# A change to a kernel

A Trainium2 kernel in raw Bass. Each change is traced through the code before it is run; then its result is given, and at the end why.

## The inputs

The reference program's inputs, by name, type and shape:

~~~text
x: float32 [8, 256, 128]
ctx_1024: float32 [8, 64, 128]
mask_BxSxS2_bk0: bool [8, 256, 64]
L0_xattn_ln1_g: float32 [128]
L0_xattn_ln1_b: float32 [128]
L0_xattn_ln2_g: float32 [128]
L0_xattn_ln2_b: float32 [128]
L0_xattn_ln3_g: float32 [128]
L0_xattn_ln3_b: float32 [128]
L0_xattn_a1_wq: float32 [128, 128]
L0_xattn_a1_wk: float32 [128, 128]
L0_xattn_a1_wv: float32 [128, 128]
L0_xattn_a1_wo: float32 [128, 128]
L0_xattn_a1_bo: float32 [128]
L0_xattn_a2_wq: float32 [128, 128]
L0_xattn_a2_wk: float32 [128, 128]
L0_xattn_a2_wv: float32 [128, 128]
L0_xattn_a2_wo: float32 [128, 128]
L0_xattn_a2_bo: float32 [128]
L0_xattn_ff_w1: float32 [128, 1024]
L0_xattn_ff_b1: float32 [1024]
L0_xattn_ff_w2: float32 [512, 128]
L0_xattn_ff_b2: float32 [128]
L0_xattn_d_q1: float32 [1]
L0_xattn_d_k1: float32 [1]
L0_xattn_d_v1: float32 [1]
L0_xattn_d_w1: float32 [1]
L0_xattn_d_q2: float32 [1]
L0_xattn_d_k2: float32 [1]
L0_xattn_d_v2: float32 [1]
L0_xattn_d_w2: float32 [1]
L1_xattn_qn_w: float32 [128]
L1_xattn_qn_b: float32 [128]
L1_xattn_cn_w: float32 [128]
L1_xattn_cn_b: float32 [128]
L1_xattn_n2_w: float32 [128]
L1_xattn_n2_b: float32 [128]
L1_xattn_q_w: float32 [128, 128]
L1_xattn_kv_w: float32 [128, 256]
L1_xattn_proj_w: float32 [128, 128]
L1_xattn_proj_b: float32 [128]
L1_xattn_fc1_w: float32 [128, 512]
L1_xattn_fc1_b: float32 [512]
L1_xattn_fc2_w: float32 [512, 128]
L1_xattn_fc2_b: float32 [128]
L2_xattn_W_qkv: float32 [384, 128]
L2_xattn_b_qkv: float32 [384]
L2_xattn_W_o: float32 [128, 128]
L2_xattn_b_o: float32 [128]
L2_xattn_ln_gamma: float32 [128]
L2_xattn_ln_beta: float32 [128]
L3_xattn_sa_wq: float32 [128, 128]
L3_xattn_sa_bq: float32 [128]
L3_xattn_sa_wk: float32 [128, 128]
L3_xattn_sa_bk: float32 [128]
L3_xattn_sa_wv: float32 [128, 128]
L3_xattn_sa_bv: float32 [128]
L3_xattn_sa_wo: float32 [128, 128]
L3_xattn_sa_bo: float32 [128]
L3_xattn_ca_wq: float32 [128, 128]
L3_xattn_ca_bq: float32 [128]
L3_xattn_ca_wk: float32 [128, 128]
L3_xattn_ca_bk: float32 [128]
L3_xattn_ca_wv: float32 [128, 128]
L3_xattn_ca_bv: float32 [128]
L3_xattn_ca_wo: float32 [128, 128]
L3_xattn_ca_bo: float32 [128]
L3_xattn_ln1_g: float32 [128]
L3_xattn_ln1_b: float32 [128]
L3_xattn_ln2_g: float32 [128]
L3_xattn_ln2_b: float32 [128]
L3_xattn_ln3_g: float32 [128]
L3_xattn_ln3_b: float32 [128]
L3_xattn_router_w: float32 [128, 8]
L3_xattn_router_b: float32 [8]
L3_xattn_e_w1: float32 [8, 128, 512]
L3_xattn_e_b1: float32 [8, 512]
L3_xattn_e_w2: float32 [8, 512, 128]
L3_xattn_e_b2: float32 [8, 128]
~~~

## The kernel

This version passes the check below. Parts that the changes do not touch are left out, as marked.

~~~python
from collections import Counter
from contextlib import ExitStack
import numpy as np
import concourse.bass as bass
from concourse import mybir
F32 = mybir.dt.float32
BF16 = mybir.dt.bfloat16
F16 = mybir.dt.float16
U8 = mybir.dt.uint8
I8 = mybir.dt.int8
ALU = mybir.AluOpType
ACT = mybir.ActivationFunctionType
AX = mybir.AxisListType
P = 128
NBATCH = 8
SEQ = 256
CTX = 64
D = 128
H = 16
# ... lines 20 to 29 left out
WEIGHT_SCALE = 64.0
# ... lines 31 to 33 left out
class Attention:
    def __init__(self, name, over_self, norm="pre", bias=True):
        self.name, self.over_self = name, over_self
# ... lines 37 to 41 left out
        self.units = NBATCH * self.per_batch
        self.steps = 2 * self.per_batch
        self.table, n, m, s = {}, 0, 0, 0
        for p in range(self.first, self.last + 1):
            for t in range(self.steps):
                for j, items in enumerate(self.rounds[t % self.per_batch]):
# ... lines 48 to 57 left out
    def batch(self, p, t, kind):
        return 2 * p + (t - self.delay.get(kind, 0)) // self.per_batch + self.ahead[kind]
# ... lines 60 to 64 left out
    def round(self, p, t, j):
        if t < 0:
            p, t = p - 1, t + self.steps
        if j >= len(self.rounds[t % self.per_batch]):
# ... lines 69 to 74 left out
    def rounds_before(self, p, t):
        if t < 0:
            p, t = p - 1, t + self.steps
        if isinstance(p, int):
            return 1 + self.ordinal(max((at[0] for key, at in self.table.items() if key < (p, t, 0)), default=-1))
        t = next(x for x in range(t, self.steps) if self.rounds[x % self.per_batch])
        return self.round(p, t, 0)[0]
# ... lines 82 to 109 left out
class QuantAttention(Attention):
# ... lines 111 to 114 left out
    def shape(self):
        self.heads = UNIT // self.keys
        self.per_batch = 2 * H // self.heads
# ... lines 118 to 162 left out
    CrossAttention("x2", norm="none"),
    SelfAttention("sa", norm="post"),
    CrossAttention("ca", norm="post"),
    FeedForward("moe", norm="post", experts=EXPERTS),
]
SQUARE = ["a1_q", "a1_k", "a1_v", "a1_o", "a2_q", "a2_k", "a2_v", "a2_o", "x1_v", "x1_o", "x2_v", "x2_o",
          "sa_v", "sa_o", "ca_v", "ca_o"]
STACKED = ["x1", "x2", "sa", "ca"]
EVICTED = {"T": "hT_made", "Q": "q_lo", "QK": "qk_lo", "G": "x_added", "V": "v_made", "K": "ctx_lo", "W": "ctx_valued",
           "C": "chunk_hT"}
COLUMNS = ["a1_g", "a1_b", "a2_g", "a2_b", "f0_g", "f0_b", "x1_g", "x1_b", "f1_g", "f1_b", "sa_g", "sa_b",
           "ca_g", "ca_b", "moe_g", "moe_b", "cn_g", "cn_b"]
ROWS = ["a1_o", "a2_o", "f0_o", "x1_o", "f1_o", "x2_o", "sa_o", "ca_o", "sa_g", "sa_b", "ca_g", "ca_b",
        "moe_g", "moe_b", "out_g", "out_b", "x2_v", "sa_v", "ca_v"]
POST = {"sa": "sa", "ca": "ca", "moe": "moe"}
LOAD_ORDER = ["x", "a", "rows", "x_rest", "b", "c", "ff", "moe"]
EXP1, EXP2 = 3, 18
BIASED = 8
HI_BY_VECTOR = 1
STEPS = ["q1", "k1", "v1", "w1", "q2", "k2", "v2", "w2"]
def counts(layer):
    if isinstance(layer, FeedForward):
        n = NCHUNK * layer.tiles
        c = dict(bn=NBATCH, stats=NBATCH, eps_added=NBATCH, rstd=NBATCH, z=NBATCH, x_based=NBATCH,
                 chunk_turned=NCHUNK, chunk_hT=NCHUNK, up=n, act=n, down=n if layer.experts > 1 else NCHUNK,
                 taken=NCHUNK * layer.experts)
        if layer.norm == "post":
            c["x_scaled"] = NBATCH
        if layer.gated:
            c["gated"] = n
        if layer.experts > 1:
            c.update(hT_part=2 * NCHUNK, u_hi=n // 4, split=n, chain=NCHUNK * layer.chain, routed=NCHUNK * 3, route_exp=NCHUNK * 2, logits=NCHUNK * 3)
        return c
    if isinstance(layer, CrossAttention):
        c = dict(t_done=NBATCH, q_done=NBATCH, g_done=NBATCH, hT_made=NBATCH, q_hi=NBATCH, q_lo=NBATCH, x_added=NBATCH,
                 x_based=NBATCH, scored=2 * layer.HALVES, scored_t=2 * layer.HALVES, context_out=NBATCH,
                 valued=2 * NBATCH, den_ready=NBATCH, context_ready=NBATCH, ctx_done=3, ctx_hi=1, ctx_lo=1,
                 ctx_keyed=1, ctx_keyed_v=1, ctx_valued=2)
        for name in ("maxed", "max_hi", "max_split", "max_turned", "max_landed", "exped"):
            c[name] = layer.HALVES
        if layer.norm != "none":
            for name in ("bn", "stats", "eps_added", "rstd", "z"):
                c[name] = NBATCH
        if layer.norm == "post":
            c["x_scaled"] = NBATCH
        c["shifted"] = NBATCH if layer.norm != "none" else 2
        return c
    if isinstance(layer, SelfAttention):
        n, banks = layer.UNITS, layer.UNITS * layer.banks
        c = dict(scored=banks, maxed=banks, scored_t=banks, exped=banks, max_scaled=n, max_hi=n, max_split=n,
                 max_turned=n, max_landed=n, valued=n, keyed=n, keyed_v=n)
        for name in ("t_done", "qk_done", "v_done", "g_done", "hT_made", "qk_hi", "qk_lo", "v_made", "x_added", "x_based",
                     "bn", "stats", "eps_added", "rstd", "shifted", "z", "x_scaled", "context_out", "den_ready",
                     "context_ready"):
            c[name] = NBATCH
        return c
    n = layer.units
    c = dict(round_done=layer.total[0], round_free=layer.total[0], part=layer.total[1],
# ... lines 221 to 226 stand in the diff
TOTAL, BASE = Counter(), []
for _layer in LAYERS:
    BASE.append(Counter(TOTAL))
    for _name, _count in counts(_layer).items():
        TOTAL[_name] += _count
SEMAPHORES = list(TOTAL)
def following(index):
    return (LAYERS[index + 1], BASE[index + 1]) if index + 1 < len(LAYERS) else None
A1, A2 = LAYERS[0], LAYERS[1]
JOINED = [(A1, A1.last, 0), (A2, -1, 1), (A1, A1.last, 1), (A2, -1, 2), (A1, A1.last, 2), (A2, -1, 3)]
JOINED += [x for t in range(4) for x in ((A1, A1.last, 3 + t), (A2, 0, t))]
LAST_ROUND = (A1.last, 6)
F0 = LAYERS[2]
TAIL = [(A2, 4, 0), (A2, 4, 1), (F0, 0, None), (A2, 4, 2), (F0, 0, 0), (A2, 4, 3), (F0, 0, 1), (A2, 5, 0), (F0, 0, 2),
        (A2, 5, 1), (F0, 0, 3)]
TURN_BEFORE = (4, 3)
A2.early = sum(key[:2] < (0, 3) for key in A2.table)
A1.late = (A1.table[(*LAST_ROUND, 0)][0], A2.early)
assert A1.late[0] == A1.total[0] - 1
F0, X1, F1, X2, SA, CA, MOE = LAYERS[2:]
def run_of(layer, first, last):
    return [(layer, n) for n in range(first, last + 1)]
def chunk_of(layer, c, *others):
    plan = []
    for k in range(layer.tiles):
        plan += [(layer, (c, k))] + [x for at, x in others if at == k]
    return plan + [(layer, (c, "end"))] + [x for at, x in others if at == "end"]
def context_of(layer):
    return [(layer, (name,)) for name in ("keys", "values0", "values1", "last")]
PLAN = [(F0, (0, "end"))] + chunk_of(F0, 1)
PLAN += chunk_of(F0, 2, *zip((0, 1, 2, 3), [(X1, ("norm",)), (X1, ("normed",))] + context_of(X1)[:2]))
PLAN += chunk_of(F0, 3, *zip((0, 1, 2, 2, 3, 3), context_of(X1)[2:] + run_of(X1, -4, -1)))
PLAN += run_of(X1, 0, 17) + [(F1, (0, "turn"))]
PLAN += chunk_of(F1, 0, (0, (X1, 19)), (2, (X1, 20)))
PLAN.insert(PLAN.index((F1, (0, 0))), (X1, 18))
PLAN += chunk_of(F1, 1, *zip(range(4), context_of(X2))) + chunk_of(F1, 2)
PLAN += chunk_of(F1, 3, *zip((0, 0, 1, 2, 3), run_of(X2, -4, 0)))
PLAN += run_of(X2, 1, 12) + run_of(SA, -9, -7) + run_of(X2, 13, 13) + run_of(SA, -6, -5) + run_of(X2, 14, 14)
PLAN += run_of(SA, -4, -3) + run_of(X2, 15, 16) + run_of(SA, -2, -1)
PLAN += [x for n in range(4) for x in ((X2, 17 + n), (SA, n))] + run_of(SA, 4, 24)
PLAN += [x for n in range(4) for x in ((SA, 25 + n), context_of(CA)[n])]
PLAN += [x for n in range(9) for x in ((CA, n - 4), (SA, 29 + n))] + run_of(CA, 5, 16)
HEAD = [(CA, 17), (MOE, (0, "turn")), (CA, 18), (MOE, (0, "route")), (CA, 19), (MOE, (0, "first")), (CA, 20)]
ROUND, _last = {}, {}
for _layer, _step in PLAN + HEAD:
    for _kind, _x in _layer.rounds_of(_step):
        if 0 <= _x < NBATCH:
            _bank = 0 if _layer is MOE else 1 - max(_last, key=lambda bank: _last[bank][1], default=1)
            ROUND[_layer.name, _kind, _x] = (_bank, _last.get(_bank, (None,))[0])
            _last[_bank] = ((_layer.name, _kind, _x), len(ROUND))
LAST_ON_SECOND = _last[1][0]
def evicted(key):
    name, kind, x = key
    base = BASE[[layer.name for layer in LAYERS].index(name)]
    return EVICTED[kind], base[EVICTED[kind]] + x + 1
def live(index, count=NBATCH):
    return not isinstance(index, int) or 0 <= index < count
def wait(eng, sem, value):
    if not isinstance(value, int) or value > 0:
        eng.wait_ge(sem, value)
# ... lines 287 to 293 left out
    after = following(LAYERS.index(L))
# ... lines 295 to 297 left out
def build(nc, ins, out):
    with ExitStack() as ctx:
# ... lines 300 to 303 left out
        X = sb("X", [P, NBATCH, 2, D])
# ... lines 305 to 312 left out
        score_scale = sb("score_scale", [P, 2])
        neg_scale = sb("neg_scale", [P, 2])
# ... lines 315 to 369 left out
        neg_raw = sb("neg_raw", [P, 4, H])
        neg_max = sb("neg_max", [P, 4, H])
# ... lines 372 to 408 left out
        S = {n: ctx.enter_context(nc.semaphore("s_" + n)) for n in SEMAPHORES}
# ... lines 410 to 453 left out
        LOADS = {
            "x": [(X[:, 0:2, :, :], x_in[:, 0:2])],
            "a": [(cols[:, :], ins["cols"]), (steps[:, :], ins["steps"].partition_broadcast(P)),
                  (ident[:, :], ins["ident"]), (picks[:, :], ins["picks"]),
                  (square[:, 0:squares, :], ins["square"][:, 0:squares])],
            "rows": [(rows[:, :, :].rearrange("p r d -> p (r d)"), ins["rows"].partition_broadcast(P))],
            "x_rest": [(X[:, 2:NBATCH, :, :], x_in[:, 2:NBATCH])],
            "b": [(square[:, squares:, :], ins["square"][:, squares:]), (ctxT[:, :, :, :], ins["ctxT"]),
                  (ctx_rows[:, :, :], ins["ctx_rows"]),
                  (causal_f[:, :, :], ins["causal"]), (mask_u8[:, :, :, :], ins["mask"]),
                  (maskT_u8[:, :, :], ins["maskT"]),
                  (stack_bias[:, :, :, :], ins["stack_bias"])],
            "c": [(plain[:, :, :, :].rearrange("p l w (q k) -> p (l w q) k", q=QUADS),
                   ins["stacked"].rearrange("p l w q k -> p (l w q) k")[:, :, 0:32])],
            "ff": [(ff0_up[:, :], ins["ff0_up"]), (ff0_down[:, :, :], ins["ff0_down"].rearrange("(t p) d -> p t d", p=P)),
                   (ff1_up[:, :], ins["ff1_up"]), (ff1_down[:, :, :], ins["ff1_down"].rearrange("(t p) d -> p t d", p=P)),
                   (ff_bias[:, :], ins["ff_bias"])],
            "moe": [(moe_up[:, :, :], ins["moe_up"].rearrange("e d f -> d e f")),
                    (moe_down[:, :, :, :], ins["moe_down"].rearrange("e (t p) d -> p e t d", p=P)),
                    (router_w[:, :], ins["router_w"]), (router_b[:, :], ins["router_b"].partition_broadcast(P)),
                    (moe_b2[:, :], ins["moe_b2"]), (ranks[:, :, :], ins["ranks"])],
        }
        N_LOADS = {k: 16 * len(v) for k, v in LOADS.items()}
        V_SETUP = 20
        block = ctx.enter_context(nc.Block())
        @block.sync
        def _(sp):
            for name in LOAD_ORDER:
                for dst, src in LOADS[name]:
                    sp.dma_start(dst, src).then_inc(loaded[name], 16)
            index = [L.name for L in LAYERS].index("sa")
            L, B = LAYERS[index], BASE[index]
            for n in range(L.UNITS):
                b, u = n // QUADS, n % QUADS
                src = slice(32 * u, 32 * u + 32)
                if u == 0:
                    sp.wait_ge(S["qk_lo"], B["qk_lo"] + b + 1)
                if n in (0, QUADS):
                    sp.wait_ge(S["scored_t"], B["scored_t"] - (8 if n == 0 else 0))
                if n >= QUADS:
                    sp.wait_ge(S["keyed"], B["keyed"] + n - QUADS + 1)
                    sp.wait_ge(S["keyed_v"], B["keyed_v"] + n - QUADS + 1)
                    sp.wait_ge(stacked[u], STACK * b)
                if n >= 2 * QUADS:
                    sp.wait_ge(S["scored_t"], B["scored_t"] + L.banks * (n - 2 * QUADS + 1))
                for x, part in enumerate((0, 1, 0)):
                    sp.dma_start(KS[32 * x:32 * x + 32, u, :], qk_parts[src, b % 2, 1, part, :]).then_inc(stacked[u], 16)
                for x, part in enumerate((0, 0, 1)):
                    sp.dma_start(QS[32 * x:32 * x + 32, b % 2, u, :], qk_parts[src, b % 2, 0, part, :])\
                      .then_inc(stacked[u], 16)
            out_v = out.rearrange("b (t p) d -> p b t d", p=P)
            with sp.Fori(0, NBATCH // 2) as i:
                for u in range(2):
                    b = 2 * i + u
                    sp.wait_ge(fin["done"], b + 1)
                    sp.dma_start(out_v[:, b, :, :], final[:, u, :, :]).then_inc(fin["stored"], 16)
            sp.wait_ge(fin["stored"], 16 * NBATCH)
        @block.tensor
        def _(pe):
            def quant_scores(L, B, p, t):
                n, u, b = L.steps * p + t, t % L.per_batch, t // L.per_batch % 2
                if not live(n, L.units):
# ... lines 516 to 522 stand in the diff
                tile = P * (u // 4 if L.over_self else u)
                dst = SC[t % 2]
                if L.over_self:
                    group = slice(32 * (u % 4), 32 * (u % 4) + 32)
                    for h in (0, 512):
                        if h:
                            wait(pe, S["exped"], B["exped"] + n - 1)
                        last = pe.matmul(dst[:, h:h + 512], QS[group, b, 0, tile:tile + P], KBD[group, b, h:h + 512],
                                         start=True, stop=True)
                else:
                    for g in range(2):
                        group = slice(64 * g, 64 * g + 64)
                        if g:
                            wait(pe, S["subbed"], B["subbed"] + n - 1)
                        last = pe.matmul(dst[:, 512 * g:512 * g + 512], QS[group, b, 0, tile:tile + P],
                                         KBD[group, b, 0:8 * CTX], start=True, stop=True)
                last.then_inc(S["scored"], 1)
            def quant_turn(L, B, p, t):
                t -= L.lag
                n, ring = L.steps * p + t, t % 4
                if not live(n, L.units):
                    return
                made = "normed" if L.over_self else "rounded"
                wait(pe, S[made], B[made] + n + 1)
                wait(pe, S["landed"], B["landed"] + n - 1)
                dst = TP[t % 2][:, :].bitcast(F16)
                for k in range(8):
                    last = pe.transpose(dst[:, P * k:P * k + P], E16[:, ring, P * k:P * k + P], ident16[:, :])
                last.then_inc(S["turned"], 1)
            def quant_values(L, B, p, t):
                t -= L.lag + 1
                n, u, b = L.steps * p + t, t % L.per_batch, t // L.per_batch % 2
                if not live(n, L.units):
                    return
                wait(pe, S["landed"], B["landed"] + n + 1)
                if u == 0:
                    wait(pe, S["context_out"], B["context_out"] + L.batch(p, t, "M"))
                    if not L.over_self:
                        wait(pe, S["v_cast"], B["v_cast"] + L.batch(p, t, "M") + 1)
                src, at = PT16[:, t % 2, :], P * (u // 4 if L.over_self else u)
                for j in range(2):
                    for g in range(4):
                        c = 256 * g + P * j
                        value = V16[:, b, j, 4 * g + u % 4, :] if L.over_self else VC16[:, b, 2 * g + j, :]
                        last = pe.matmul(CO[32 * g:32 * g + 32, at:at + P], value, src[:, c:c + P],
                                         start=(j == 0 and (u % 4 == 0 or not L.over_self)),
                                         stop=(j == 1 and (u % 4 == 3 or not L.over_self)), skip_group_check=True)
                last.then_inc(S["valued"], 1)
            def query_scores(L, B, n, k):
                if not live(n, L.UNITS):
                    return
                u, b = n % QUADS, n // QUADS
                if k == 0:
                    pe.wait_ge(stacked[u], STACK * (b + 1))
                    pe.wait_ge(S["keyed"], B["keyed"] + n + 1)
                    pe.wait_ge(S["keyed_v"], B["keyed_v"] + n + 1)
                m = L.banks * n + k
                dst = SQ[m % 2]
                wait(pe, S["maxed"], B["maxed"] + max(m - 1, 0))
                keys = KBD[0:96, b % 2, UNIT * u:UNIT * u + UNIT].rearrange("p (g k) -> p g k", g=4)
                i, heads, kn = (0, slice(0, 4), P) if k == 0 else (1, slice(2 * k - 2, 2 * k), SEQ)
                view = dst.rearrange("p (g k) -> p g k", k=kn)
                pe.matmul(view, QS[0:96, b % 2, u, P * i:P * i + P], keys[:, heads, 0:kn], start=True, stop=False,
# ... lines 586 to 597 left out
            def turn_parts(L, B, n, ring):
# ... lines 599 to 602 left out
                for i in range(2):
                    last = pe.transpose(TP[0][:, :].bitcast(BF16)[:, P * i:P * i + P], max_parts[:, ring, i, :],
                                        ident_b[:, :])
                last.then_inc(S["max_turned"], 1)
            def key_scores(L, B, n, k):
# ... lines 608 to 614 left out
                kt, heads, qn = (0, range(2 * k, 2 * k + 2), SEQ) if k < 2 else (1, range(4), P)
                view = SK[m % 2].rearrange("p (g q) -> p g q", q=qn)
                for i, g in enumerate(heads):
# ... lines 618 to 670 left out
            def half_scores(L, B, n):
                if not live(n, L.HALVES):
                    return
                b, a, ring = n // 2, n % 2, n // 2 % 4
# ... lines 675 to 684 left out
                wait(pe, S["maxed"], B["maxed"] + n)
# ... lines 686 to 690 left out
                for i in range(2):
                    for part, (q, k) in enumerate(((0, 0), (0, 1), (1, 0))):
                        for x in range(2):
                            group = slice(32 * (2 * a + x), 32 * (2 * a + x) + 32)
                            last = pe.matmul(SQ[x][:, 256 * i:256 * i + 256], q_parts[group, ring, q, P * i:P * i + P],
# ... lines 696 to 700 left out
            def half_keys(L, B, n):
                if not live(n, L.HALVES):
                    return
                b, a, ring = n // 2, n % 2, n // 2 % 4
# ... lines 705 to 712 left out
                for j in range(2):
                    for part, (q, k) in enumerate(((0, 0), (0, 1), (1, 0))):
                        for x in range(2):
                            group = slice(32 * (2 * a + x), 32 * (2 * a + x) + 32)
                            pe.matmul(SK[x][:, 256 * j:256 * j + 256],
                                      KCTX[group, b, k, 2 * j:2 * j + 2, :].rearrange("p g k -> p (g k)"),
                                      q_parts[group, ring, q, :], start=(not L.masked and j == 0 and part == 0),
# ... lines 720 to 741 left out
            def cross_round(L, B, kind, x):
# ... lines 743 to 746 left out
                if kind == "T":
# ... lines 748 to 751 left out
                    for i in range(2):
                        src = X[:, x, i, :] if L.norm == "none" else z[:, x % 2, i, :]
# ... lines 754 to 807 left out
            def round_of(L, B, p, t, j):
# ... lines 809 to 811 left out
                wait(pe, S["round_free"], B["round_free"] + at[0])
                bank = RD
                items = [x for x in L.rounds[t % L.per_batch][j] if live(L.batch(p, t, x[0][0]))]
# ... lines 815 to 839 left out
            BANK_READERS = ("exped", "maxed", "subbed", "landed", "max_landed", "context_out", "round_free", "act",
                            "hT_made", "q_lo", "qk_lo", "v_made", "x_added", "ctx_lo", "ctx_valued", "gated", "taken", "chunk_hT", "routed")
            def early_chunk(L, c, k):
                B = BASE[LAYERS.index(L)]
                if k is None:
                    pe.wait_ge(S["round_free"], B["round_free"] - 2)
# ... lines 846 to 850 left out
            def quant_step(L, p, t):
# ... lines 852 to 856 left out
                B, n_rounds = BASE[LAYERS.index(L)], len(L.rounds[t % L.per_batch])
# ... lines 858 to 876 left out
            def up(L, B, c, k):
# ... lines 878 to 882 left out
                if L is F1 and c == 0 and k < 2:
                    pe.wait_ge(S["exped" if k else "maxed"], B["exped" if k else "maxed"])
# ... lines 885 to 928 left out
            def experts(L, B):
# ... lines 930 to 977 left out
                    last.then_inc(S["logits"], 1)
                def chunk(c, following):
                    for k in range(L.tiles):
                        if not (isinstance(c, int) and c == 0 and k < 2):
                            up(c, k)
                        if k == 16:
                            turn_combine(c)
                        if k == 22:
                            expert_bias(c)
                        if k == 26 and following:
                            chunk_turn(L, B, c + 1)
                        if k == 30 and following:
                            router(c + 1)
                        if k > 1:
                            down(c, k - 2)
                    down(c, L.tiles - 2)
                    down(c, L.tiles - 1)
                def head(c, k):
                    if k == "turn":
                        pe.wait_ge(loaded["moe"], N_LOADS["moe"])
                        chunk_turn(L, B, c)
                    if k == "route":
                        pe.wait_ge(S["context_out"], B["context_out"])
                        router(c)
                    if k == "first":
                        pe.wait_ge(weights_split, 6 * EXPERTS)
                        pe.wait_ge(S["maxed"], B["maxed"])
                        pe.wait_ge(S["exped"], B["exped"])
                        up(c, 0)
                        up(c, 1)
                for layer, step in HEAD:
                    if layer is L:
                        head(*step)
                    else:
                        plan_step(layer, step)
                chunk(0, True)
                with pe.Fori(1, NCHUNK - 1) as c:
                    chunk(c, True)
                chunk(NCHUNK - 1, False)
            pe.wait_ge(loaded["a"], N_LOADS["a"])
            pe.wait_ge(setup_v, V_SETUP)
            pe.wait_ge(regrouped, 1)
            for i, L in enumerate((A1, A2)):
                if L is A2:
                    pe.wait_ge(loaded["b"], N_LOADS["b"])
                    pe.wait_ge(loaded["ff"], N_LOADS["ff"])
                attention(L, BASE[i])
            for s in BANK_READERS:
                if s != "chunk_hT":
                    wait(pe, S[s], BASE[2][s])
            for L, step in PLAN:
                plan_step(L, step)
            experts(MOE, BASE[-1])
        @block.scalar
        def _(act):
            def quant_exps(L, B, p, t):
                n, ring = L.steps * p + t, t % 4
                if not live(n, L.units):
# ... lines 1036 to 1043 stand in the diff
                                          bias=neg_max[:, ring, h:h + 1], scale=scale,
                                          accum_out=row_sum[:, ring, h:h + 1])
                    if h == (1 if L.over_self else BIASED - 1):
                        last.then_inc(S["exped_half"], 1)
                if not L.over_self:
                    act.wait_ge(S["subbed"], B["subbed"] + n + 1)
                    rest = E[:, ring, CTX * BIASED:]
                    last = act.activation(rest, rest, ACT.Exp, scale=scale)
                last.then_inc(S["exped"], 1)
            def land_halves(L, B, n):
                if not live(n, L.UNITS):
                    return
                act.wait_ge(S["max_turned"], B["max_turned"] + n + 1)
                wait(act, S["scored_t"], B["scored_t"] + L.banks * (n - 2 * QUADS + 1))
                act.activation(QS[96:P, n // QUADS % 2, n % QUADS, :], TP[0][96:P, :].bitcast(F16)[:, 0:SEQ], ACT.Copy)\
                   .then_inc(S["max_landed"], 1)
            def exps(L, B, n, k):
                if not live(n, L.UNITS):
                    return
                m = L.banks * n + k
                act.wait_ge(S["scored_t"], B["scored_t"] + m + 1)
                if k == 0:
                    wait(act, S["valued"], B["valued"] + n - 1)
                act.activation(PT[:, n % 2, 512 * k:512 * k + 512], SK[m % 2], ACT.Exp).then_inc(S["exped"], 1)
            def parts_hi(L, B, x):
                if not live(x):
                    return
                src = bank_of(L, "QK", x)
                act.wait_ge(S["qk_done"], B["qk_done"] + x + 1)
                if x >= 2:
                    for u in range(QUADS):
                        act.wait_ge(stacked[u], STACK * (x - 1))
                for i in range(2):
                    last = act.activation(qk_parts[:, x % 2, i, 0, :], src[:, SEQ * i:SEQ * i + SEQ], ACT.Identity,
                                          bias=plain_bias[:, STACKED.index(L.name), i:i + 1])
                last.then_inc(S["qk_hi"], 1)
            def self_step(L, B, n):
                b, t = n // QUADS, n % QUADS
                if t == 3:
                    cross_take_context(L, B, b - 1)
                exps(L, B, n - 2, 0)
                if t == 0:
                    parts_hi(L, B, b + 1)
                exps(L, B, n - 2, 1)
                if t == 1:
                    take_turned(L, B, b + 2)
                land_halves(L, B, n - 1)
                exps(L, B, n - 2, 2)
                if t == 0:
                    cross_normed(L, B, b + 2)
            def context_hi(L, B):
                act.wait_ge(S["ctx_done"], B["ctx_done"] + 1)
                if L is X1:
                    act.wait_ge(float_v, V_FLOAT)
                if L is CA:
                    for u in range(QUADS):
                        act.wait_ge(stacked[u], STACK * (NBATCH - 1))
                dst, src = ctx_parts[:, 0, :], bank_of(L, "K", 0)[:, :]
                if L.bias:
                    ins_ = act.activation(dst, src, ACT.Identity, bias=plain_bias[:, STACKED.index(L.name), 1:2])
                else:
                    ins_ = act.activation(dst, src, ACT.Copy)
                ins_.then_inc(S["ctx_hi"], 1)
            def make_masks():
                act.wait_ge(loaded["b"], N_LOADS["b"])
                act.activation(maskT_b[:, :, :].rearrange("p b q -> p (b q)"), maskT_u8.rearrange("p b q -> p (b q)"),
                               ACT.Copy, scale=MASKED)
                act.activation(mask_b[:, :, :, :].rearrange("p b t k -> p (b t k)"),
                               mask_u8.rearrange("p b t k -> p (b t k)"), ACT.Copy, scale=MASKED).then_inc(masks_made, 1)
            def queries_hi(L, B, x):
# ... lines 1114 to 1121 left out
                else:
                    ins_ = act.activation(dst, src, ACT.Copy)
                ins_.then_inc(S["q_hi"], 1)
            def take_turned(L, B, x):
# ... lines 1126 to 1129 left out
                if L.norm == "none":
                    ins_ = act.activation(dst, src, ACT.Copy)
                else:
                    ins_ = act.activation(dst, src, ACT.Identity, bias=col(L.name + "_b"), scale=col(L.name + "_g"))
                ins_.then_inc(S["hT_made"], 1)
            def half_land(L, B, n):
# ... lines 1136 to 1139 left out
                act.activation(max_in[:, n % 2, :], TP[0][:, :].bitcast(BF16)[:, 0:SEQ], ACT.Copy)\
# ... lines 1141 to 1149 left out
            def cross_take_context(L, B, x):
# ... lines 1151 to 1154 left out
                act.activation(raw_context[:, x % 2, :], CO[:, :], ACT.Copy).then_inc(S["context_out"], 1)
            def cross_normed(L, B, x):
# ... lines 1157 to 1164 left out
                for i in range(2):
                    last = act.activation(z[:, x % 2, i, :], X[:, y, i, :], ACT.Identity, bias=shift[:, x % 2, i:i + 1],
                                          scale=rstd[:, x % 2, i:i + 1])
# ... lines 1168 to 1180 left out
            def round_off(L, B, p, t):
                n, ring = L.steps * p + t - 2, (t - 2) % 4
# ... lines 1183 to 1186 left out
                act.activation(E16[:, ring, :], E[:, ring, :], ACT.Copy, bias=HALF).then_inc(S["rounded"], 1)
            def quant_take_context(L, B, p, t):
                if (t - L.lag - 1) % L.per_batch:
# ... lines 1190 to 1193 left out
                act.wait_ge(S["valued"], B["valued"] + L.per_batch * (batch + 1))
                scale = out_scale[:, 0:1] if L.name == "a1" else out_scale[:, 1:2]
                act.activation(context[:, b, :], CO[:, 0:SEQ], ACT.Copy, scale=scale).then_inc(S["context_out"], 1)
            def cross_casts(L, B, p, t):
                at = L.round(p, t, 0)
                batch, b = L.batch(p, t, "Q"), L.batch(0, t, "Q") % 2
                if live(batch):
                    act.wait_ge(S["round_free"], B["round_free"] + at[0] + 1)
                    act.activation(QS[:, b, 0, :], q8[:, at[3], 0:SEQ], ACT.Copy).then_inc(S["q_cast"], 1)
                at = L.round(p, t, 1)
                batch, b = L.batch(p, t, "V"), L.batch(0, t, "V") % 2
                if live(batch):
                    act.wait_ge(S["round_free"], B["round_free"] + at[0] + 1)
                    wait(act, S["valued"], B["valued"] + L.per_batch * (batch - 1))
                    src = q8[:, at[3], 0:P].rearrange("p (g m a c) -> p g m a c", g=4, m=2, a=2)
                    for i in range(2):
# ... lines 1210 to 1212 left out
                        last = act.activation(dst, src[rows_, :, :, i, :], ACT.Copy)
                    last.then_inc(S["v_cast"], 1)
            def quant_step(L, p, t):
# ... lines 1216 to 1223 left out
                if not L.over_self and t % L.per_batch == 0:
# ... lines 1225 to 1238 left out
                B = BASE[LAYERS.index(L)]
                if L is SA:
                    self_step(L, B, step)
                elif isinstance(L, CrossAttention):
                    if step == ("keys",):
                        context_hi(L, B)
                    elif not isinstance(step, tuple):
                        cross_step(L, B, step)
                elif L is not MOE and isinstance(step[1], int):
                    activate(L, B, *step)
                    if L is F0 and step == (1, 1):
                        make_masks()
            def experts(L, B):
                banks = (*SQ, *SK)
                for s in ("scored_t", "valued"):
                    act.wait_ge(S[s], B[s])
                def chunk(c):
                    for k in range(L.tiles):
                        n = L.tiles * c + k
                        act.wait_ge(S["up"], B["up"] + n + 1)
                        wait(act, S["down"], B["down"] + n - 3)
                        bias = ff_bias[:, 12 + k:13 + k]
                        last = act.activation(U_full[:, k % 4, :], banks[k % 4], ACT.Gelu, bias=bias,
                                              scale=1 / WEIGHT_SCALE)
                        if k % 4 != HI_BY_VECTOR:
                            last = act.activation(U_parts[:, k % 4, 0, :], banks[k % 4], ACT.Gelu, bias=bias,
                                                  scale=1 / WEIGHT_SCALE)
                        last.then_inc(S["act"], 1)
                chunk(0)
                with act.Fori(1, NCHUNK) as c:
                    chunk(c)
            act.wait_ge(setup_v, V_SETUP)
            for i, L in enumerate((A1, A2)):
                if L is A2:
                    act.wait_ge(loaded["ff"], N_LOADS["ff"])
                attention(L, BASE[i])
            for L, step in PLAN + HEAD:
                plan_step(L, step)
            experts(MOE, BASE[-1])
        @block.vector
        def _(dve):
            def norm_stats(B, batch, b, name="bn", name2="stats", sems=S):
                for i in range(2):
                    last = dve.bn_stats(bn[:, b, i, :], X[:, batch, i, :])
                last.then_inc(sems[name], 1)
                wait_apart(dve, sems[name], B[name] + batch + 1, dve_order)
                for i in range(2):
                    last = dve.bn_aggr(mv[:, b, i, :], bn[:, b, i, :])
                last.then_inc(sems[name2], 1)
            def norm_apply(B, batch, b, sems=S, z=z):
                wait(dve, sems["rstd"], B["rstd"] + batch + 1)
                for i in range(2):
                    last = dve.tensor_scalar(z[:, b, i, :], X[:, batch, i, :], mv[:, b, i, 0:1], rstd[:, b, i:i + 1],
                                             ALU.subtract, ALU.mult)
                last.then_inc(sems["z"], 1)
            def quant_maxima(L, B, p, t):
                n, ring = L.steps * p + t, t % 4
                if not live(n, L.units):
# ... lines 1297 to 1308 stand in the diff
                                      ALU.subtract).then_inc(S["subbed"], 1)
            def maxima(L, B, n, k):
                if not live(n, L.UNITS):
                    return
                m, ring = L.banks * n + k, n % 2
                if k == 0:
                    wait(dve, S["max_split"], B["max_split"] + n - 1)
                dve.wait_ge(S["scored"], B["scored"] + m + 1)
                if k == 0:
                    dst, src = neg_quad[:, ring, 0, :], SQ[m % 2].rearrange("p (h k) -> p h k", k=P)
                else:
                    dst, src = neg_quad[:, ring, 1, 2 * k - 2:2 * k], SQ[m % 2].rearrange("p (h k) -> p h k", k=SEQ)
                dve.tensor_reduce(dst, src, AX.X, ALU.max, negate=True).then_inc(S["maxed"], 1)
            def invert_sums(L, B, p, t):
                n, pair, ring = L.steps * p + t - 2, L.steps // 2 * p + (t - 2) // 2, slice((t - 2) % 4, (t - 2) % 4 + 2)
                if t % 2 or not live(n, L.units):
                    return
                dve.wait_ge(S["exped"], B["exped"] + n + 2)
                sums = row_sum[:, ring, 0:L.heads]
                if not L.over_self:
                    dve.tensor_reduce(row_sum[:, ring, BIASED:], E[:, ring, CTX * BIASED:].rearrange(
                        "p r (h k) -> p r h k", k=CTX), AX.X, ALU.add).then_inc(S["row_summed"], 1)
                    dve.wait_ge(S["row_summed"], B["row_summed"] + pair + 1)
                i = STEPS.index("w1" if L.name == "a1" else "w2")
                dve.tensor_scalar(row_sum_w[:, ring, 0:L.heads], sums, steps[:, i:i + 1], None, ALU.mult)\
                   .then_inc(S["raw_sum"], 1)
                dve.wait_ge(S["raw_sum"], B["raw_sum"] + pair + 1)
                dve.reciprocal(inv_sum[:, ring, 0:L.heads], row_sum_w[:, ring, 0:L.heads]).then_inc(S["summed"], 1)
            def quant_land(L, B, p, t):
                t -= L.lag
                n, ring = L.steps * p + t, t % 2
                if not live(n, L.units):
                    return
                wait(dve, S["valued"], B["valued"] + n - 1)
                dve.wait_ge(S["turned"], B["turned"] + n + 1)
                dve.tensor_scalar(PT16[:, ring, :], TP[t % 2][:, :].bitcast(F16), HALF + QMAX, -HALF, ALU.min,
                                  ALU.add).then_inc(S["landed"], 1)
            def round_of(L, B, p, t, j):
                at = L.round(p, t, j)
                if at is None:
                    return
                r, m, s, h = at
                bank = RD
                items = [x for x in L.rounds[t % L.per_batch][j] if live(L.batch(p, t, x[0][0]))]
                done = [0]
                def part(ins):
                    done[0] += 1
                    ins.then_inc(S["part"], 1)
                    dve.wait_ge(S["part"], B["part"] + m + done[0])
                dve.wait_ge(S["round_done"], B["round_done"] + r + 1)
                if items[0][0] == "Q0":
                    int_items(L, B, bank, items, p, t, h, m).then_inc(S["round_free"], 1)
                    return
                for kind, c in items:
                    b, batch = L.batch(0, t, kind[0]) % 2, L.batch(p, t, kind[0])
                    if kind == "T":
                        dst, src = hT[:, b, :], bank[:, c:c + SEQ]
                        last = dve.tensor_scalar(dst, src, col(L.name + "_g"), col(L.name + "_b"), ALU.mult, ALU.add)
                    elif kind == "G":
                        dve.wait_ge(S["x_based"], B["x_based"] + batch + 1)
                        x = X[:, batch, :, :]
                        last = dve.tensor_tensor(x, bank[:, c:c + SEQ].rearrange("p (t d) -> p t d", t=2), x, ALU.add)
                    else:
                        if not L.over_self:
                            wait(dve, S["q_cast"], B["q_cast"] + min(batch + 2, NBATCH))
                        else:
                            wait(dve, S["valued"], B["valued"] + L.per_batch * (batch - 1))
                        last = value_item(L, bank, c, b, h, part)
                last.then_inc(S["round_free"], 1)
            def int_items(L, B, bank, items, p, t, h, m):
                for kind, c in items if L.over_self else items[::-1]:
                    i = STEPS.index(kind[0].lower() + L.name[1])
                    nk = SEQ if kind == "Q0" or L.over_self else CTX
                    if kind == "K0":
                        wait(dve, S["keyed"], B["keyed"] + L.batch(p, t, "K"))
# ... lines 1384 to 1477 left out
            def half_max(L, B, n):
# ... lines 1479 to 1482 left out
                dve.tensor_reduce(neg_half[:, n % 2, :, :, :].rearrange("p x i g -> p (x i g)"),
                                  SC[0][:, :].rearrange("p (h k) -> p h k", k=CTX), AX.X, ALU.max, negate=True)\
                    .then_inc(S["maxed"], 1)
# ... lines 1486 to 1497 left out
            def add_to_x(L, B, x):
# ... lines 1499 to 1503 left out
                dve.tensor_tensor(X[:, x, :, :], src, X[:, x, :, :], ALU.add).then_inc(S["x_added"], 1)
# ... lines 1505 to 1592 left out
            def quant_step(L, p, t):
# ... lines 1594 to 1596 left out
                i, o = LAYERS.index(L), t % L.per_batch
# ... lines 1598 to 1609 left out
                for j in range(len(L.rounds[t % L.per_batch])):
# ... lines 1611 to 1630 left out
            def chunk_of_x(c):
                batches = slice(2 * c, 2 * c + 2) if isinstance(c, int) else bass.ds(2 * c, 2)
                return X[:, batches, :, :].rearrange("p b t d -> p (b t d)")
# ... lines 1634 to 1648 left out
            def experts(L, B):
# ... lines 1650 to 1715 left out
                def routing(c, part):
# ... lines 1717 to 1726 left out
                    if part == 0:
# ... lines 1728 to 1730 left out
                        link(TR(route_s[:, 0, :], v(0), AX.X, ALU.max))
                        link(TT(v(1), v(0), wide(0), ALU.subtract))
                        assert done[0] == EXP1
                    if part == 1:
                        dve.wait_ge(S["route_exp"], 2 * c + 1)
                        link(TR(route_s[:, 1, :], v(2), AX.X, ALU.add))
                        link(dve.reciprocal(route_s[:, 2, :], route_s[:, 1, :]))
                        link(TT(v(3), v(2), wide(2), ALU.mult))
                        link(TR(route_s[:, 3, :], v(3), AX.X, ALU.max))
                    if part == 2:
                        link(TT(v(4), v(3), wide(3), ALU.is_equal))
                        link(TT(v(5), v(4), ranks[:, :, :], ALU.mult))
                        link(TR(route_s[:, 7, :], v(5), AX.X, ALU.max))
                        link(TT(v(8), ranks[:, :, :], wide(7), ALU.is_equal))
                    if part == 3:
                        link(dve.scalar_tensor_tensor(v(7), v(8), -2.0, v(3), ALU.mult, ALU.add))
                        link(TR(route_s[:, 6, :], v(7), AX.X, ALU.max))
                        link(TT(v(4), v(7), wide(6), ALU.is_equal))
                    if part == 4:
                        link(TT(v(5), v(4), ranks[:, :, :], ALU.mult))
                        link(TR(route_s[:, 7, :], v(5), AX.X, ALU.max))
# ... lines 1752 to 1791 left out
            def setup():
# ... lines 1793 to 1811 left out
                link(dve.tensor_tensor(score_scale[:, :], pair[:, :, 0], pair[:, :, 1], ALU.mult))
                link(dve.tensor_scalar(neg_scale[:, :], score_scale[:, :], -SCALE, None, ALU.mult))
                link(dve.tensor_scalar(score_scale[:, :], score_scale[:, :], SCALE, None, ALU.mult))
# ... lines 1815 to 1819 left out
            def setup_float(part):
# ... lines 1821 to 1830 left out
                if part == 1:
                    link(dve.tensor_copy(causal_b[:, :, :], causal_f[:, :, :]))
                    link(dve.tensor_reduce(key_pair[:, :], ident[:, 96:P].rearrange("p (g r) -> p r g", g=QUADS)[:, 0:2, :],
                                           AX.X, ALU.add))
# ... lines 1835 to 1838 left out
                    link(dve.tensor_reduce(part_rows[:, :], ident[:, :].rearrange("p (q r) -> p r q", q=QUADS)[:, 0:8, :],
                                           AX.X, ALU.add))
# ... lines 1841 to 1870 left out
            wait(dve, S["round_free"], BASE[2]["round_free"])
# ... lines 1872 to 1875 left out
        def _(pool):
# ... lines 1877 to 1881 left out
            def base(L, B, batch, b):
                wait_apart(pool, S["z"], B["z"] + batch + 1, pool_order)
                x = X[:, batch, :, :]
# ... lines 1885 to 1893 left out
            def split_halves(L, B, n):
                if not live(n, L.UNITS):
                    return
                pool.wait_ge(S["maxed"], B["maxed"] + L.banks * (n + 1))
# ... lines 1898 to 1906 left out
            def quad_keys(L, B, n):
# ... lines 1908 to 1916 left out
                last.then_inc(S["keyed"], 1)
# ... lines 1918 to 1925 left out
            def normalise(L, B, p, t):
                n, pair, ring = L.steps * p + t - 2, L.steps // 2 * p + (t - 2) // 2, (t - 2) % 4
# ... lines 1928 to 1930 left out
                if L.over_self:
                    if live(n - 4, L.units):
                        wait_apart(pool, S["turned"], B["turned"] + n - 3, pool_order)
                    for h in range(L.heads):
                        last = pool.tensor_scalar(E16[:, ring, SEQ * h:SEQ * h + SEQ], E[:, ring, SEQ * h:SEQ * h + SEQ],
                                                  inv_sum[:, ring, h:h + 1], HALF, ALU.mult, ALU.add)
                else:
                    e = E[:, ring, :].rearrange("p (h k) -> p h k", h=H)
                    last = pool.tensor_tensor(e, e, inv_sum[:, ring, :, None].to_broadcast([P, H, CTX]), ALU.mult)
                last.then_inc(S["normed"], 1)
            def keys(L, B, p, t):
                if t % L.per_batch:
# ... lines 1943 to 1952 left out
                last.then_inc(S["keyed"], 1)
# ... lines 1954 to 1959 left out
            def half_split(L, B, n):
                if not live(n, L.HALVES):
                    return
                pool.wait_ge(S["maxed"], B["maxed"] + n + 1)
# ... lines 1964 to 1980 left out
            def cross_base(L, B, x):
                if L.norm == "none" and live(x):
                    pool.wait_ge(S["t_done"], B["t_done"] + x + 1)
                    pool.tensor_tensor(X[:, x, :, :], X[:, x, :, :], row(L.name + "_o")[:, None, :].to_broadcast([P, 2, D]),
# ... lines 1985 to 2002 left out
            def quant_step(L, p, t):
                if L is F0:
                    return
                i, o = LAYERS.index(L), t % L.per_batch
# ... lines 2007 to 2104 left out
            def regroup():
                pool.wait_ge(loaded["a"], N_LOADS["a"])
                for i, name in enumerate(("a1_q", "a1_k")):
                    heads = w(name).rearrange("p (i g d) -> p g i d", i=4, g=4)
                    last = pool.tensor_copy(by_unit[:, i, :].rearrange("p (g i d) -> p g i d", g=4, i=4), heads)
# ... lines 2110 to 2190 left out
~~~

## The check

Each version is built for the chip and then run in the instruction-level simulator with its race detector on. The run must end, and the outputs must be finite and agree with the reference within bounds. A version can fail by a data race, a semaphore race, a deadlock, NaN or inf, wrong values, a read of memory that it has not written, or a refusal by the build. The simulator fills memory that was never written with NaN and refuses most reads of bytes that still belong to an earlier tile.

## Change 1, to the kernel above

~~~diff
--- before.py
+++ after.py
@@ -221,6 +221,8 @@
              bn=NBATCH, stats=NBATCH, eps_added=NBATCH, rstd=NBATCH, z=NBATCH, x_based=NBATCH, context_out=NBATCH)
     c.update(scored=n, maxed=n, exped=n, raw_sum=n // 2, summed=n // 2, normed=n, turned=n, landed=n, valued=n,
              keyed=NBATCH, raw_max=n, exped_half=n)
+    if layer.over_self:
+        c["scaled_max"] = n
     if not layer.over_self:
         c.update(subbed=n, row_summed=n // 2, rounded=n, q_cast=NBATCH, v_cast=NBATCH)
     return c
@@ -516,7 +518,7 @@
                     return
                 wait(pe, S["exped_half"], B["exped_half"] + n - 1)
                 if u == 0:
-                    wait(pe, S["round_free"], B["round_free"] + L.rounds_before(p, t))
+                    wait(pe, S["round_free"], B["round_free"] + L.rounds_before(p, t - L.per_batch + 1))
                     wait(pe, S["keyed"], B["keyed"] + L.batch(p, t, "M") + 1)
                     if not L.over_self:
                         wait(pe, S["q_cast"], B["q_cast"] + L.batch(p, t, "M") + 1)
@@ -1036,8 +1038,13 @@
                     return
                 scale = score_scale[:, 0:1] if L.name == "a1" else score_scale[:, 1:2]
                 act.wait_ge(S["maxed"], B["maxed"] + n + 1)
+                if L.over_self:
+                    act.activation(neg_max[:, ring, 0:L.heads], neg_raw[:, ring, 0:L.heads], ACT.Copy, scale=score_scale[:, 0:1])\
+                       .then_inc(S["scaled_max"], 1)
                 used = "normed" if L.over_self else "rounded"
                 wait(act, S[used], B[used] + n - 3)
+                if L.over_self:
+                    act.wait_ge(S["scaled_max"], B["scaled_max"] + n + 1)
                 for h in range(L.heads if L.over_self else BIASED):
                     head = slice(L.keys * h, L.keys * h + L.keys)
                     last = act.activation(E[:, ring, head], SC[t % 2][:, head], ACT.Exp,
@@ -1297,12 +1304,14 @@
                     return
                 src = SC[t % 2][:, :].rearrange("p (h k) -> p h k", k=L.keys)
                 dve.wait_ge(S["scored"], B["scored"] + n + 1)
-                dve.tensor_reduce(neg_raw[:, ring, 0:L.heads], src, AX.X, ALU.max).then_inc(S["raw_max"], 1)
-                dve.wait_ge(S["raw_max"], B["raw_max"] + n + 1)
-                biased, layer = (L.heads, 0) if L.over_self else (BIASED, 1)
-                dve.tensor_scalar(neg_max[:, ring, 0:biased], neg_raw[:, ring, 0:biased],
-                                  neg_scale[:, layer:layer + 1], None, ALU.mult).then_inc(S["maxed"], 1)
-                if not L.over_self:
+                if L.over_self:
+                    dve.tensor_reduce(neg_raw[:, ring, 0:L.heads], src, AX.X, ALU.max, negate=True)\
+                       .then_inc(S["maxed"], 1)
+                else:
+                    dve.tensor_reduce(neg_raw[:, ring, 0:L.heads], src, AX.X, ALU.max).then_inc(S["raw_max"], 1)
+                    dve.wait_ge(S["raw_max"], B["raw_max"] + n + 1)
+                    dve.tensor_scalar(neg_max[:, ring, 0:BIASED], neg_raw[:, ring, 0:BIASED], neg_scale[:, 1:2], None,
+                                      ALU.mult).then_inc(S["maxed"], 1)
                     wait(dve, S["rounded"], B["rounded"] + n - 3)
                     dve.tensor_tensor(E[:, ring, CTX * BIASED:].rearrange("p (h k) -> p h k", k=CTX), src[:, BIASED:, :],
                                       neg_raw[:, ring, BIASED:, None].to_broadcast([P, H - BIASED, CTX]),
~~~

### Trace

1. The diff, hunk by hunk.
   - `counts`: adds `scaled_max = n` for an over_self layer. The line `keyed=NBATCH, raw_max=n, exped_half=n` is context and stays, for both kinds of quant layer.
   - PE `quant_scores`: the `round_free` threshold at `u == 0` moves from `rounds_before(p, t)` to `rounds_before(p, t - L.per_batch + 1)`. For the over_self layer it guards operand `QS`.
   - ScalarE `quant_exps`: for over_self, a Copy of `neg_raw[:, ring]` to `neg_max[:, ring]` scaled by `score_scale[:, 0:1]`, incrementing `scaled_max`, with a wait on it before the exps.
   - VectorE `quant_maxima`: for over_self, one negated reduce into `neg_raw` increments `maxed`. The `raw_max` increment, its wait and the `neg_scale` multiply remain only in the cross branch.

2. Sizes. `quant_maxima` used `(L.heads, 0) if L.over_self else (BIASED, 1)` and `quant_exps` takes column 0 for "a1", so A1 is the over_self layer and A2 the cross one. A1's matmuls fill 1024 columns with keys of 256, so heads = 4, per_batch = 2·16/4 = 8, steps = 16, units = 8·8 = 64. A2 has keys of 64, heads = 16, per_batch = 2, steps = 4 (which agrees with `TAIL` running (A2,4,0..3) and then (A2,5,0)), units = 16. BASE[0] is empty; BASE[1] holds counts(A1).

3. Arithmetic of the new scale. Is the sign kept? Before: max · neg_scale, with `neg_scale = score_scale * -SCALE`. Now: (−max) · (score_scale · SCALE). `setup` computes `neg_scale` from the unscaled value first and multiplies `score_scale` afterwards, so the two products are equal. The Trainium skill's ScalarE page gives func(scale·in + bias) with a [P,1] pointer scale allowed, and the operands are fp32 in SBUF by the look of their use. ScalarE waits for `setup_v` before `attention`, so `score_scale` is written. Values are sound.

4. `neg_max` read after write on ScalarE. For n = 0: `maxed` ≥ 1, the Copy increments `scaled_max` to 1, and the engine waits for `scaled_max` ≥ 0+0+1. For n = 30: ≥ 31, with 31 Copies issued. For n = 63: ≥ 64. Each wait sits after its own increment in program order and one engine raises the semaphore, so it neither hangs nor is ambiguous. A2 does not use it.

5. Can the new Copy overwrite `neg_max[ring]` while the exps of n − 4 read it, or the reduce overwrite `neg_raw[ring]` while the Copy of n − 4 reads it? At n = 30 PE waits `exped_half` ≥ 29, so unit 28's half is done, and unit 26 with it. The reduce waits `scored` ≥ 31, so it starts after that. Unit 26's Copy was finished before its exps by the `scaled_max` wait. `exped_half` comes at h = 1, so for unit 28 the last exps may still run, but those of unit 26 precede it on the strict FIFO, and in between `SC[t % 2]` at h = 512 waits `exped` ≥ n − 1 = 29, which finishes unit 28 whole. Both hazards are ordered.

6. The weaker `round_free` wait. For A1 at t = 8 the argument is 1, at t = 0 it is −7, which becomes (p − 1, 9). It now counts rounds of steps up to t − 8. Is the symbolic branch buildable? `next(x for x in range(9, 16) ...)` needs a nonempty round list; `LAST_ROUND = (A1.last, 6)` shows step offset 6 has one, so x ≤ 14 exists. For A2 the argument is t − 1; `cross_casts` waits for the Q round's `round_free` and then increments `q_cast`, which PE still awaits, so QS of A2 stays covered.

7. QS of A1 is written from the Q0 round by VectorE. In that round `int_items` takes Q before K when over_self, and PE still waits for `keyed` ≥ batch + 1, which GpSimd raises from the K values. Whether the GpSimd `keys` waits for that round's `round_free` stands in lines 1943 to 1952, which are left out; the delay and ahead tables that place the round are left out too. The printed code suggests cover through `keyed` but does not close it. A possible race stays open at low weight.

8. The removed `raw_max` increment. Who raises `raw_max` now? Only the else branch of `quant_maxima`, once per A2 unit. What does its wait demand? `dve.wait_ge(S["raw_max"], B["raw_max"] + n + 1)`. `counts(A1)` still returns `raw_max=n` with n = 64, and `TOTAL[_name] += _count` followed by `BASE.append(Counter(TOTAL))` gives BASE[1]["raw_max"] = 64.

9. By hand. Through A1, 64 units leave `raw_max` at 0. A2 unit 0: VectorE waits for `scored`, issues the reduce, `raw_max` becomes 1, then it waits for ≥ 64 + 0 + 1 = 65. The next increment is unit 1's reduce, behind this wait on the same queue. Even all 16 A2 units would reach only 16. In the passing code A1 supplied exactly the 64, one per unit, so no other source can be part of that total. VectorE stops for ever.

10. What follows the stop: `maxed` for A2 unit 0 never comes, so ScalarE's `act.wait_ge(S["maxed"], ...)` stops, then PE, then GpSimd, and sync on `fin["done"]`. Nothing else clears or raises the semaphore in the printed lines.

11. Other totals. `maxed` is still 64 for A1, one reduce each; `exped_half` and `exped` are unchanged; `scaled_max` matches its 64. Only `raw_max` disagrees with its increments.

12. Weighing. The scale arithmetic, the ring reuse and the self-wait hold. The `round_free` relaxation is possible trouble only through unprinted lines. The missing 64 counts of `raw_max` are certain on every schedule, reached at A2's first unit, so the forecast is a hang with VectorE waiting for 65 on a semaphore at 1.

Verdict before the run: it deadlocks (chance of passing: 2 in 100).

### Result

The version deadlocked.

~~~text
DeadlockException: Deadlock detected!
simulate(): machine quiescent with 32 timeline(s) still parked — deadlock:
  core 0 I-11521: parked on SemWait { wait: SyncWait { sync_type: semaphore, id: 120, ant_name: Some("s_raw_max"), wait_mode: sem_ge_imm, wait_value: Some(65), wait_reg: None }, receive_overhead_ns: 7 }
  core 0 I-14626: parked on SemWait { wait: SyncWait { sync_type: semaphore, id: 102, ant_name: Some("s_part"), wait_mode: sem_ge_imm, wait_value: Some(26), wait_reg: None }, receive_overhead_ns: 35 }
[cut]
~~~

## Trying a fix

Steps 8 and 9 found this fault: `s_raw_max` is parked at `wait_value: Some(65)`, A2's first wait, because `counts` still credits A1 with `raw_max=n`. The repair must count `raw_max` only for the cross layer, the one that still raises it.

~~~diff
--- before.py
+++ after.py
@@ -221,9 +221,9 @@
              bn=NBATCH, stats=NBATCH, eps_added=NBATCH, rstd=NBATCH, z=NBATCH, x_based=NBATCH, context_out=NBATCH)
     c.update(scored=n, maxed=n, exped=n, raw_sum=n // 2, summed=n // 2, normed=n, turned=n, landed=n, valued=n,
-             keyed=NBATCH, raw_max=n, exped_half=n)
+             keyed=NBATCH, exped_half=n)
     if layer.over_self:
         c["scaled_max"] = n
     if not layer.over_self:
-        c.update(subbed=n, row_summed=n // 2, rounded=n, q_cast=NBATCH, v_cast=NBATCH)
+        c.update(raw_max=n, subbed=n, row_summed=n // 2, rounded=n, q_cast=NBATCH, v_cast=NBATCH)
     return c
 TOTAL, BASE = Counter(), []
~~~

`BASE[1]["raw_max"]` becomes 0, so A2's unit n waits for n + 1, which its own reduce supplies; the semaphore still exists through A2's count. The patch adds no instruction. The risk is a fault hidden by the hang: the weaker `round_free` threshold may leave an operand of `quant_scores` uncovered. The run did get through A1 to A2's first unit, and `keyed` and `q_cast` remain, so a pass is more likely. Chance of passing: 77 in 100.

The patched version passed the check.

The pass confirms that the repaired count ends the hang and that no second fault shows in the simulator; the patched version was not run on a chip. The patch cures the fault in the count itself, adds no wait and gives up no part of the change. The weaker `round_free` wait and the new Copy passed only together with the rest, so neither is proven alone. The try's words "did get through A1" say too much: `JOINED` lists A1's last steps, 4 to 6, after A2's step (0, 0), so the parked wait shows only that VectorE had come to A2's first unit, not that A1 was finished.

## Why change 1 failed

The deciding rule comes from the code: a layer's base must equal the increments that the layers before it issue in all, where that layer's waits add the base to its own count. In the passing kernel A1 protected A2's wait by raising `raw_max` once per unit. The link to the parked `s_part` wait is not shown. A chip would hang too, since no instruction supplies the missing increments; that is not run.

The trace in hindsight. The forecast was right, and steps 8 and 9 decided it. Step 10 is false in "sync on `fin["done"]`": the sync block first runs the SA loop, whose first wait is `sp.wait_ge(S["qk_lo"], B["qk_lo"] + b + 1)`, ahead of any output wait. Its order for ScalarE, PE and GpSimd partly rests on left-out step lines. Step 7 left the weaker `round_free` wait open, on left-out lines. The patched version keeps that wait and passes, so the checker finds no race there; for the chip this settles nothing. The pass likewise includes the new Copy and the `scaled_max` wait of steps 3 to 5.

To carry over. When an increment is removed for one layer kind but its name stays in a shared table of per-layer counts, recount that table: the later layers' waits on that semaphore add the base it yields.
